# A change to a kernel

A Trainium2 kernel in raw Bass. Each change is traced through the code before it is run; then its result is given, and at the end why.

## The inputs

From the reference program:

~~~python
kernel_name = 'mk_gnn_resnorm_d2_gnn_r32_80f83f'
~~~

The reference program's inputs, by name, type and shape:

~~~text
x: float32 [3125, 16]
src: int32 [100000]
dst: int32 [100000]
edge_attr_8: float32 [100000, 8]
node_vec1: float32 [3125, 1]
L0_gnn_W_msg_tp: float32 [16, 8, 16]
L0_gnn_W_msg_lin: float32 [16, 16]
L0_gnn_W_upd_tp: float32 [16, 16, 16]
L0_gnn_W_upd_lin: float32 [16, 16]
L1_gnn_W1: float32 [64, 32]
L1_gnn_b1: float32 [64]
L1_gnn_W2: float32 [16, 64]
L1_gnn_b2: float32 [16]
~~~

## The kernel

This version passes the check below. Parts that the changes do not touch are left out, as marked.

~~~python
from contextlib import ExitStack
import concourse.bass as bass
from concourse import mybir
ALU = mybir.AluOpType
ACT = mybir.ActivationFunctionType
F32 = mybir.dt.float32
BF16 = mybir.dt.bfloat16
F16 = mybir.dt.float16
I16 = mybir.dt.int16
I32 = mybir.dt.int32
AX = mybir.AxisListType.X
EP = 125
CH = 16
# ... lines 14 to 16 left out
NB = 5
NA = 5
BLOCKS = NA * NB
WIN = 2
PADB = 32
LEAD = 6
STEPS = 4
# ... lines 24 to 31 left out
class Chain:
    def __init__(self, eng, sem, per_step=0):
        self.eng, self.sem, self.per, self.base, self.k = eng, sem, per_step, 0, 0
    def step(self, s):
        assert self.k in (0, self.per)
        self.base, self.k = s * self.per, 0
    def link(self, ins, between=None):
        self.k += 1
        ins.then_inc(self.sem, 1)
        if between is not None:
            between()
        self.eng.wait_ge(self.sem, self.base + self.k)
def run_tiles(eng, tiles, front, back):
# ... lines 45 to 48 left out
    with eng.Fori(3, tiles - 2, 2) as i:
# ... lines 50 to 53 left out
    front(tiles - 1, 1)
    back(tiles - 2, 0)
    back(tiles - 1, 1)
def run_steps(eng, tiles, step, depth):
    for t in range(LEAD):
        step(t, t)
    with eng.Fori(LEAD, tiles - STEPS + 1, STEPS) as i:
        for u in range(STEPS):
            step(i + u, LEAD + u)
    for t in range(tiles, tiles + depth):
# ... lines 64 to 66 left out
def live(t, j, tiles):
    return -1 if isinstance(t, int) and not 0 <= t - j < tiles else 0
def early(s, n):
    return isinstance(s, int) and s < n
def gnn_resnorm_kernel(nc, x, src, dst, dst_flat, edge_attr, w_msg_tp, w_msg_lin, w_upd_tp, w_upd_lin,
                       w1_t, b1, w2_t, b2, out):
    N, D = x.shape
# ... lines 74 to 76 left out
    S = E // (EP * CH)
    C = S * CH
    FULLB, TAIL = N // P, N % P
    KM = D * DE
    MW = PARTS * D + 2
# ... lines 82 to 90 left out
    assert S * EP * CH == E and S % 2 == 0 and (S - LEAD) % STEPS == 0 and KM == P and BLOCKS * P >= N and 2 * HID == P
    with ExitStack() as ctx:
        def sb(name, shape, dt=F32):
            return ctx.enter_context(nc.sbuf_tensor(name, shape, dt))
        def ps(name, shape):
            return ctx.enter_context(nc.psum_tensor(name, shape, F32))
        def sem(name):
            return ctx.enter_context(nc.semaphore(name))
        table_s = nc.dram_tensor("table_s", (BLOCKS * P, 2 * D), F32, kind="Internal").ap()
        dst16 = nc.dram_tensor("dst16", (E,), I16, kind="Internal").ap()
        table_d = nc.dram_tensor("table_d", (BLOCKS * P, 2 * D), F32, kind="Internal").ap()
        acc = ps("acc", [P, 3, 512])
        tp = ps("tp", [P, 2, 512])
        mm = ps("mm", [P, 2, 512])
        vv = ps("vv", [P, 512])
        iota_n = sb("iota_n", [P, NT], I16)
        iota_p = sb("iota_p", [P, 1], I32)
        part_id = sb("part_id", [P, 1])
        ident = sb("ident", [P, P])
        zeros = sb("zeros", [P, 512], BF16)
        w_msg = sb("w_msg", [P, D])
        w_upd = sb("w_upd", [P, 2, D])
        bd_msg = sb("bd_msg", [P, P])
        bd_upd = sb("bd_upd", [P, P])
        w1 = sb("w1", [P, 2, 2 * HID])
        w2 = sb("w2", [2 * HID, 2 * D])
        bias1 = sb("bias1", [2 * HID, 1])
        bias2 = sb("bias2", [PARTS, CH, 2, D])
        bias2_parts = sb("bias2_parts", [PARTS, CH, 2, D], BF16)
        ones_parts = sb("ones_parts", [PARTS, P], BF16)
        past_row = sb("past_row", [PARTS, 1])
        idx = [sb("src_idx", [EP, C], I32), sb("dst_idx", [EP, C], I32)]
        idx_now = sb("idx_now", [EP, 4, 2, CH], I32)
        within = [sb("src_within", [EP, C]), sb("dst_within", [EP, C])]
        within_win = within[1][:].bitcast(I16).rearrange("p (c t) -> p c t", t=2)
        TEP = TE + 4
        near_or_span = sb("near_or_span", [P, 2 * WIN * TEP], BF16)
        hot_t = near_or_span[:].rearrange("p (k w e) -> p k w e", k=2, w=WIN)
        in_span = [sb("src_in_span", [EP, C, NA, 2], BF16)[:],
                   near_or_span[0:EP, 0:C * NA * 2].rearrange("p (c a t) -> p c a t", a=NA, t=2)]
        xn = sb("xn", [P, BLOCKS, D])
        agg = sb("agg", [P, PADB, D])
        aggl = sb("aggl", [P, PADB, D])
        deg = sb("deg", [P, BLOCKS])
        dis = sb("dis", [P, BLOCKS])
        tmp = sb("tmp", [P, BLOCKS, D])
        tmp2 = sb("tmp2", [P, BLOCKS, D])
        stat = sb("stat", [P, BLOCKS])
        root = sb("root", [P, BLOCKS])
        inv = sb("inv", [P, BLOCKS])
        newton = sb("newton", [P, BLOCKS])
        x1 = sb("x1", [P, BLOCKS, D])
        xz = sb("xz", [P, BLOCKS, 3 * D])
        hot_space = sb("hot_space", [P, 2 * CH * NT], BF16)
        hots = hot_space[0:EP, :].rearrange("p (k c n) -> p k c n", k=2, c=CH)
# ... lines 146 to 149 left out
        fidx = space32[0:EP, 0:C]
        span = space32[0:EP, C:2 * C]
        dst_int = space32[0:EP, 2 * C:3 * C].bitcast(I32)
        dst_short = sb("dst_short", [EP, C], I16)
# ... lines 154 to 157 left out
        passed = space32[0:1, 3 * C:3 * C + S * (BLOCKS - 1)].rearrange("p (s b) -> p s b", s=S)
        base = sb("base", [1, S])
        near_row = sb("near_row", [1, S])
        base_i = sb("base_i", [1, S], I32)
        near = sb("near", [1, 1])
        near_i = sb("near_i", [1, 1], I32)
# ... lines 164 to 185 left out
        t1 = small_space[:, 4 * CH * D:6 * CH * D].rearrange("p (c t d) -> p c t d", c=CH, t=2)
        edge_space = sb("edge_space", [EP, 2 * CH * D * DE])
        outer = edge_space[:].rearrange("p (k c i j) -> p k c i j", k=2, c=CH, i=D)
        gath = edge_space[:].rearrange("p (k c f d) -> p k c f d", k=4, c=CH, f=4)
        outer_t = sb("outer_t", [P, 2, 512])
        msg = sb("msg", [EP, 2, CH, 2, D])
        rest = aggl[0:EP].rearrange("p (c w) d -> p c w d", c=CH)
        part_space = sb("part_space", [EP, max(2 * 2 * CH * YW, CH * MW)], BF16)
        parts = part_space[:, 0:CH * MW].rearrange("p (c m) -> p c m", m=MW)
# ... lines 195 to 205 left out
        sq = agg[0:EP].rearrange("p (c w) d -> p c w d", c=CH)
# ... lines 207 to 209 left out
        idx_in = sem("idx_in")
# ... lines 211 to 220 left out
        near_rows = [sem(f"near_rows{i}") for i in range(4)]
        tab_made = sem("tab_made")
# ... lines 223 to 248 left out
        idx2_placed = sem("idx2_placed")
# ... lines 250 to 256 left out
        part_made = sem("part_made")
        split_chain = sem("split_chain")
        prod_made = sem("prod_made")
        hot_made = sem("hot_made")
        dhot_made = sem("dhot_made")
        hot_used = sem("hot_used")
        prod_used = sem("prod_used")
        acc_zero = sem("acc_zero")
        acc_done = sem("acc_done")
        sums_out = sem("sums_out")
        node_pe = sem("node_pe")
        node_act = sem("node_act")
        node_dve = sem("node_dve")
        node_chain = sem("node_chain")
        table_ready = sem("table_ready")
        table_out = sem("table_out")
        rows2_in = [sem("rows2_in0"), sem("rows2_in1")]
        xt_pe = sem("xt_pe")
        xt_out = sem("xt_out")
        h_pe = sem("h_pe")
        h_out = sem("h_out")
# ... lines 278 to 283 stand in the diff
        hot2_made = sem("hot2_made")
        hot2_used = sem("hot2_used")
        prod2_used = sem("prod2_used")
        acc2_zero = sem("acc2_zero")
        acc2_done = sem("acc2_done")
        sums2_out = sem("sums2_out")
        out_ready = sem("out_ready")
        out_stored = sem("out_stored")
        x_lo = x[0:FULLB * P, :].rearrange("(h p) d -> p h d", p=P)
        out_lo = out[0:FULLB * P, :].rearrange("(h p) d -> p h d", p=P)
        N_WEIGHT_DMAS = 2 + 2 * 8 + 3 * 2 + 3 * 2
        block = ctx.enter_context(nc.Block())
        @block.sync
        def _(sp):
            sp.dma_start(idx[0][:], src).then_inc(idx_in, 16)
            sp.dma_start(idx[1][:], dst).then_inc(idx_in, 16)
            sp.dma_start(dst_int, dst_flat.rearrange("(p k) -> p k", p=EP)).then_inc(idx_in, 16)
            def load_attr(s, k):
                sp.dma_start(attr[:, k].rearrange("p c j -> p (c j)"),
                             edge_attr[bass.ds(s, 1)].rearrange("o p f -> (o p) f")).then_inc(attr_in[k], 16)
            load_attr(0, 0)
            load_attr(1, 1)
            sp.wait_ge(consts_ready, 1)
            sp.dma_start(xn[:, 0:FULLB, :], x_lo).then_inc(nodes_in, 16)
            sp.dma_start(xn[0:TAIL, FULLB, :], x[FULLB * P:N, :]).then_inc(nodes_in, 16)
            sp.dma_start(w_msg[:], w_msg_tp.rearrange("i j h -> (i j) h")).then_inc(weights_in, 16)
            sp.dma_start(w_upd[:], w_upd_tp.rearrange("(t i) h k -> (i h) t k", t=2)).then_inc(weights_in, 16)
            for g in range(8):
                r = slice(g * D, (g + 1) * D)
                sp.dma_start(bd_msg[r, r], w_msg_lin).then_inc(weights_in, 16)
                sp.dma_start(bd_upd[r, r], w_upd_lin).then_inc(weights_in, 16)
            for j in range(2):
                r = 2 * RW * j + D
                sp.dma_start(w1[r:r + 2 * D, j, 0:HID], w1_t).then_inc(weights_in, 16)
                sp.dma_start(w1[r:r + D, j, HID:2 * HID], w1_t[D:2 * D, :]).then_inc(weights_in, 16)
                sp.dma_start(w1[r + D:r + 2 * D, j, HID:2 * HID], w1_t[0:D, :]).then_inc(weights_in, 16)
            for g in range(2):
                sp.dma_start(w2[g * HID:(g + 1) * HID, g * D:(g + 1) * D], w2_t).then_inc(weights_in, 16)
# ... lines 322 to 326 left out
            def load_dst(s, k, landed_in):
                sp.dma_start(dst_all[:, k, :],
                             bcast(dst16.rearrange("(s e) -> s e", s=S)[bass.ds(s, 1), :], (P, TE))).then_inc(landed_in[k], 16)
            sp.wait_ge(near_known, 1)
            is_near = sp.value_load(near_i[0:1, 0:1], min_val=0, max_val=1)
            with sp.If(is_near == 1):
# ... lines 333 to 344 left out
                sp.dma_start(table_s.rearrange("(h p) f -> p h f", p=P), xz[:, :, 0:2 * D]).then_inc(table_out, 16)
# ... lines 346 to 349 left out
            with sp.Else():
# ... lines 351 to 355 left out
                sp.dma_start(table_s.rearrange("(h p) f -> p h f", p=P), xz[:, :, 0:2 * D]).then_inc(table_out, 16)
# ... lines 357 to 362 left out
        def _(pool):
            nc.gpsimd.iota(iota_n[:], [[1, NT]], base=0, channel_multiplier=0).then_inc(iota_made, 1)
            nc.gpsimd.iota(iota_p[:], [[0, 1]], base=0, channel_multiplier=1).then_inc(iota_made, 1)
            nc.gpsimd.iota(block_start[:], [[P, BLOCKS - 1]], base=P, channel_multiplier=0).then_inc(iota_made, 1)
            pool.wait_ge(idx_in, 48)
            def hold(signal, count):
                pool.wait_ge(signal, count)
                pool.sem_inc(pool_held, 1)
            def gather(rows, table, which, k, c, signal):
                nc.gpsimd.indirect_dma_start(
                    rows, None, table, bass.IndirectOffsetOnAxis(ap=idx_now[:, k, which, c:c + 1], axis=0)
                ).then_inc(signal, 16)
            def place_indices(which, s, k, copied, count):
                nc.gpsimd.tensor_copy(idx_now[:, k, which, :],
                                      idx[which][:, bass.ds(s * CH, CH)]).then_inc(copied, 1)
                hold(copied, count)
            def first_rows(s, k):
                if not early(s, 2):
                    hold(outer_made, s - 1)
                place_indices(1, s, k, idx_placed, s + 1)
                for c in range(CH):
# ... lines 384 to 410 stand in the diff
                with pool.Fori(2, S - 1, 2) as i:
                    first_rows(i, 0)
                    first_rows(i + 1, 1)
                pool.wait_ge(table_out, 32)
                second_rows(0, 0)
                second_rows(1, 1)
                with pool.Fori(2, S - 1, 2) as i:
                    second_rows(i, 0)
                    second_rows(i + 1, 1)
        @block.tensor
        def _(pe):
            T = nc.tensor
            def clear_acc(done):
                for bank in range(3):
                    ins = T.matmul(acc[:, bank, :], zeros[:, 0:P], zeros[:], start=True, stop=False,
                                   skip_group_check=True)
                ins.then_inc(done, 1)
            def find_windows():
                pe.wait_ge(ends_dve, 1)
                T.transpose(tp[0:2 * S, 0, 0:EP], ends[:].rearrange("p t s -> p (t s)"),
# ... lines 431 to 446 left out
            def messages(s, k, q, slot):
                pe.wait_ge(turned_out, s * Q + q + 1)
                if q == 0 and not early(s, 1 + slot):
                    pe.wait_ge(msg_made, s - slot)
                for j in range(QC):
                    c = q * QC + j
                    ins = T.matmul(mm[0:EP, k * slot, c * D:(c + 1) * D], outer_t[:, q % 2, j * EP:(j + 1) * EP],
# ... lines 454 to 482 left out
            def add_sources(s, k, chunks, onehot, products, made, onehots, done):
# ... lines 484 to 493 left out
                if chunks.stop == CH and done is not None:
                    ins.then_inc(done, 1)
            def near_first(t, r):
# ... lines 497 to 506 left out
                def add_if(first, last):
                    if 0 <= live(t, 4, S):
                        add_sources(t - 4, (r - 4) % 2, range(first, last), hots, prod, prod_made, hots_made, scattered)
# ... lines 510 to 527 left out
            def layer_rows(s, slot, q, banks, arrived):
# ... lines 529 to 532 left out
                for j in range(2):
                    c = q * QC + 2 * j
                    ins = T.transpose(tp[:, q % banks, j * EP:(j + 1) * EP],
                                      gath[:, slot, c:c + 2].rearrange("p c f d -> p (c f d)"), ident[0:EP, 0:EP])
# ... lines 537 to 558 left out
            def near_second(t, r):
                s = t - 2
                def arrived():
                    pe.wait_ge(near_rows[(r - 2) % 4], landed(s, (r - 2) % 4, CH, 4))
# ... lines 563 to 575 left out
                def add(first, last):
# ... lines 577 to 579 left out
                    add_sources(s4, k4, range(first, last), hots2, prod2, prod2_made, hots2_made, None)
                    if first == 0 and not early(s4, 1):
                        pe.wait_ge(wtile_out, s4)
                    for c in range(first, last):
# ... lines 584 to 617 left out
            def back(s, k):
                pe.wait_ge(prod_made, s + 1)
                for c in range(CH):
# ... lines 621 to 626 left out
                    for b in range(NB):
                        ins = T.matmul(acc[:, 2, GW + b * NA:GW + (b + 1) * NA],
                                       dhot[:, c % 4, b * P:(b + 1) * P],
                                       in_span[1][:, bass.ds(s * CH + c, 1), :, 0].rearrange("p o a -> p (o a)"),
# ... lines 631 to 658 left out
            def turn_and_apply(source, weights, ready, first):
# ... lines 660 to 664 left out
                pe.wait_ge(node_act, first)
# ... lines 666 to 723 left out
        def _(act):
# ... lines 725 to 730 left out
            def out_messages(s, k, slot):
                act.wait_ge(msg_pe, s * Q + Q)
                if not early(s, 2):
                    act.wait_ge(part_made, s - 1)
                A.activation(msg[:, k].rearrange("p c t d -> p (c t d)")[:, 0:CH * D],
                             mm[0:EP, k * slot, 0:CH * D], ACT.Silu,
                             scale=float(KM) ** -0.5).then_inc(msg_made, 1)
            def place_window(s, k, width, picked_by, count, made):
                if not early(s, 2):
                    act.wait_ge(picked_by, count)
                first = act.value_load(base_i[0:1, bass.ds(s, 1)], min_val=0, max_val=BLOCKS - 1)
                A.activation(win_tab[:, k, :, 0:width],
                             rows_tab[:].rearrange("p b t r -> p b (t r)")[:, bass.ds(first, WIN), 0:width],
                             ACT.Copy).then_inc(made, 1)
            def near_first(t, r):
# ... lines 746 to 760 left out
                if 0 <= live(t, 0, S):
                    act.wait_ge(hot_t_made, WIN * (t + 1))
                    for w in range(WIN):
                        if not (early(t, 1) and w == 0):
                            act.wait_ge(counted, WIN * t + w)
                        A.activation(count_junk, hot_t[:, r % 2, w, 0:TE], ACT.Copy,
                                     accum_out=counts[:, bass.ds(t, 1), w]).then_inc(counted, 1)
# ... lines 768 to 772 left out
            def relu(s, q, banks):
                act.wait_ge(h_pe, s * Q + q + 1)
                if not (early(s, 1) and q < 2):
                    act.wait_ge(v_pe, s * Q + q - 1)
                A.activation(h[:, q % 2, 0:QC * EP], mm[:, q % banks, 0:QC * EP], ACT.Relu,
                             bias=bias1[:, 0:1]).then_inc(h_out, 1)
            def copy_vectors(s, k):
                act.wait_ge(v_pe, (s + 1) * Q)
                if not early(s, 2):
                    act.wait_ge(msg2_made, s - 1)
                A.activation(v[:, k].rearrange("p c t d -> p (c t d)"), vv[0:EP, :], ACT.Copy).then_inc(v_out, 1)
                A.activation(vsq[:, k].rearrange("p c t d -> p (c t d)"), vv[0:EP, :], ACT.Square).then_inc(v_out, 1)
            def near_second(t, r):
                if 0 <= live(t, 0, S):
                    place_window(t, r % 2, PARTS * RW, picked2_pe, t - 1, win_tab2_made)
                if 0 <= live(t, 2, S):
                    for q in range(Q):
                        copy_rows(t - 2, q, 1)
                        relu(t - 2, q, 1)
                    copy_vectors(t - 2, (r - 2) % 2)
# ... lines 793 to 799 stand in the diff
                    act.wait_ge(scattered2, t - 4 + 1)
                    if not early(t - 4, 1):
                        act.wait_ge(wsum_added, t - 4)
                    A.activation(wtile[:], mm[:, 1, 0:WIN * YW], ACT.Copy, scale=1.0 / Z_SCALE).then_inc(wtile_out, 1)
            def front2(s, k):
                copy_rows(s, 0, 2)
                copy_rows(s, 1, 2)
                relu(s, 0, 2)
                copy_rows(s, 2, 2)
                relu(s, 1, 2)
                copy_rows(s, 3, 2)
                relu(s, 2, 2)
                relu(s, 3, 2)
                copy_vectors(s, k)
            def out_messages_two(s, k):
                for q in range(Q):
                    copy_turned(s, q)
                out_messages(s, k, 1)
            def none(s, k):
                pass
# ... lines 820 to 845 left out
            with act.If(is_near == 1):
                act.wait_ge(tab_made, 1)
# ... lines 848 to 852 left out
                act.wait_ge(tab_made, 2)
                run_steps(act, S, near_second, 4)
                copy_sums(acc2_done, sums2_out, 1.0 / Z_SCALE)
            with act.Else():
                run_tiles(act, S, out_messages_two, none)
                copy_sums(acc_done, sums_out)
                node_update()
                run_tiles(act, S, front2, none)
                copy_sums(acc2_done, sums2_out, 1.0 / Z_SCALE)
            act.wait_ge(root_asked, 2)
            give_root(stat)
        @block.vector
        def _(dve):
            V = nc.vector
            ch = Chain(dve, setup)
            link = ch.link
            V.memset(zeros[:], 0.0)
            V.memset(xn[:], 0.0)
            V.memset(agg[:], 0.0)
            V.memset(aggl[:], 0.0)
            V.memset(bd_msg[:], 0.0)
            V.memset(bd_upd[:], 0.0)
            V.memset(w1[:], 0.0)
            V.memset(w2[:], 0.0)
            V.memset(ones_row[:], 1.0)
            V.memset(ones_parts[:], 1.0)
            V.memset(rows_tab[:], 0.0)
            link(V.memset(parts, 1.0))
            dve.wait_ge(iota_made, 3)
            link(V.tensor_copy(part_id[:], iota_p[:]))
            link(V.tensor_scalar(ident[:], iota_n[:, 0:P], part_id[:, 0:1], None, ALU.is_equal))
            V.tensor_scalar(part_id[:], part_id[:], 1.0, None, ALU.mult).then_inc(consts_ready, 1)
            dve.wait_ge(consts_ready, 1)
            dve.wait_ge(idx_in, 48)
            V.tensor_copy(dst_short[:], dst_int).then_inc(dst16_made, 1)
            def place(which):
                link(V.tensor_copy(fidx, idx[which][:]))
                link(V.tensor_scalar(span, fidx, float(NT), None, ALU.is_ge))
                for a in range(2, NA):
                    link(V.scalar_tensor_tensor(out=span, in0=fidx, scalar=float(NT * a), in1=span,
                                                op0=ALU.is_ge, op1=ALU.add))
                link(V.scalar_tensor_tensor(out=within[which][:], in0=span, scalar=-float(NT), in1=fidx,
                                            op0=ALU.mult, op1=ALU.add))
                for twice in range(2):
                    ins = V.tensor_tensor(in_span[which][:, :, :, twice],
                                          bcast(iota_n[0:EP, 0:NA].unsqueeze(1), (EP, C, NA)),
                                          bcast(span.unsqueeze(2), (EP, C, NA)), ALU.is_equal)
                link(ins)
            link(V.tensor_copy(fidx, idx[1][:]))
            tiles_of = fidx.rearrange("p (s c) -> p s c", c=CH)
            link(V.tensor_reduce(ends[:, 0, :], tiles_of, AX, ALU.min))
            link(V.tensor_reduce(ends[:, 1, :], tiles_of, AX, ALU.max))
            V.tensor_scalar(ends[:, 1, :], ends[:, 1, :], -1.0, None, ALU.mult).then_inc(ends_dve, 1)
            dve.wait_ge(ends_pe, 1)
            V.tensor_reduce(end_col[:], tp[0:2 * S, 0, 0:EP], AX, ALU.min).then_inc(ends_dve, 1)
            dve.wait_ge(ends_pe, 2)
            link(V.tensor_copy(end_row[:].rearrange("p t s -> p (t s)"), tp[0:1, 1, 0:2 * S]))
            link(V.tensor_tensor(passed, bcast(end_row[:, 0, :].unsqueeze(2), (1, S, BLOCKS - 1)),
                                 bcast(block_start[:].unsqueeze(1), (1, S, BLOCKS - 1)), ALU.is_ge))
            link(V.tensor_reduce(base[:], passed, AX, ALU.add))
            link(V.tensor_copy(base_i[:], base[:]))
            link(V.scalar_tensor_tensor(out=near_row[:], in0=base[:], scalar=float(P), in1=end_row[:, 1, :],
                                        op0=ALU.mult, op1=ALU.add))
            link(V.tensor_scalar(near_row[:], near_row[:], -float(WIN * P), None, ALU.is_gt))
            link(V.tensor_reduce(near[:], near_row[:], AX, ALU.min))
            for w in range(WIN):
                ins = V.tensor_scalar(base_row[:, :, w], base[:], float(w), None, ALU.add)
            ins.then_inc(ends_dve, 1)
            dve.wait_ge(ends_dve, 3)
            V.tensor_copy(near_i[:], near[:]).then_inc(near_known, 1)
            dve.wait_ge(ends_pe, 3)
            link(V.tensor_scalar(window[:].rearrange("p s w -> p (s w)"), mm[:, 0, 0:S * WIN], float(P), None,
                                 ALU.mult))
            for twice in range(2):
                ins = V.tensor_tensor(within_win[:, :, twice].rearrange("p (s c) -> p s c", c=CH), tiles_of,
                                      bcast(window[0:EP, :, 0].unsqueeze(2), (EP, S, CH)), ALU.subtract)
            link(ins)
            link(V.tensor_scalar(window[:].rearrange("p s w -> p (s w)"), window[:].rearrange("p s w -> p (s w)"),
                                 part_id[:, 0:1], None, ALU.add))
# ... lines 932 to 939 stand in the diff
                schain.step(s)
                dve.wait_ge(msg_made, s + 1)
                m = msg[:, k].rearrange("p c t d -> p (c t d)")[:, 0:CH * D].rearrange("p (c d) -> p c d", c=CH)
                rst = rest.rearrange("p c t d -> p (c t d)")[:, 0:CH * D].rearrange("p (c d) -> p c d", c=CH)
                if not early(s, 1):
                    dve.wait_ge(prod_made, s)
# ... lines 946 to 953 stand in the diff
            def spread(target, which, s, source, width):
                full = (EP, CH, NA, width // 2, 2)
                return V.tensor_tensor(
                    target.rearrange("p c a (m t) -> p c a m t", t=2),
                    bcast(source.rearrange("p c (m t) -> p c m t", t=2).unsqueeze(2), full),
                    bcast(in_span[which][:, bass.ds(s * CH, CH), :, :].unsqueeze(3), full), ALU.mult)
            def make_outer(s, k):
                if not early(s, 2):
                    dve.wait_ge(turned_pe, (s - 1) * Q)
                V.tensor_tensor(outer[:, k], bcast(xj[:, k].unsqueeze(3), (EP, CH, D, DE)),
                                bcast(attr[:, k].unsqueeze(2), (EP, CH, D, DE)), ALU.mult).then_inc(outer_made, 1)
            def turned_onehots(s, k, arrived, picked, count, made):
                dve.wait_ge(arrived[k], landed(s, k, 1))
                if not early(s, 2):
                    dve.wait_ge(picked, count)
                    if made is hot_t_made:
                        dve.wait_ge(counted, WIN * (s - 1))
                for w in range(WIN):
                    V.tensor_scalar(hot_t[:, k, w, 0:TE], dst_all[:, k, :], window[:, bass.ds(s, 1), w], None,
                                    ALU.is_equal).then_inc(made, 1)
            class onehots_between:
# ... lines 975 to 979 left out
                def emit(self):
                    self.c += 1
                    return V.tensor_scalar(self.onehot[:, self.k, self.c - 1, :], iota_n[0:EP, :],
                                           within[0][:, bass.ds(self.s * CH + self.c - 1, 1)], None, ALU.is_equal)
                def rest(self, made):
# ... lines 985 to 987 left out
            xchain = Chain(dve, xj_chain, 1)
            def near_first(t, r):
                if 0 <= live(t, 0, S):
                    turned_onehots(t, r % 2, dst_in, picked_pe, 2 * (t - 1), hot_t_made)
                if 0 <= live(t, 1, S):
                    s, k = t - 1, (r - 1) % 2
                    xchain.step(s)
                    dve.wait_ge(attr_in[k], landed(s, k, 1))
                    dve.wait_ge(picked_out, 2 * (s + 1))
                    rows = picked.rearrange("p (c t d) -> p c t d", c=CH, t=PARTS)
                    if not early(s, 2):
                        dve.wait_ge(outer_made, s - 1)
                    xchain.link(V.tensor_tensor(xj[:, k], rows[:, :, 0, :], rows[:, :, 1, :], ALU.add))
                    V.tensor_tensor(xj[:, k], xj[:, k], rows[:, :, 2, :], ALU.add).then_inc(xj_made, 1)
                    dve.wait_ge(xj_made, s + 1)
                    make_outer(s, k)
                if 0 <= live(t, 3, S):
                    s, k = t - 3, (r - 3) % 2
                    if not early(s, 2):
                        dve.wait_ge(scattered, s - 1)
                    more = onehots_between(s, k, hots)
                    split_messages(s, k, more)
# ... lines 1010 to 1016 stand in the diff
                    hchain.link(ins, more)
                z = gath[:, slot][:, :, 0:4:3, :]
                m = msg[:, k]
                vk = v[:, k]
                lk(V.tensor_reduce(rnorm[:], vsq[:, k], AX, ALU.add))
                lk(V.tensor_scalar(rnorm[:], rnorm[:], UNIT_FLOOR ** 2, 0.5, ALU.max, ALU.mult))
                lk(V.reciprocal(rnorm[:], rnorm[:]))
                lk(V.tensor_tensor(sq, vk, z, ALU.mult))
# ... lines 1025 to 1031 stand in the diff
                lk(V.tensor_reduce(scal[:], sq, AX, ALU.add))
                lk(V.tensor_tensor(scal[:], scal[:], rnorm[:], ALU.mult))
                lk(V.tensor_tensor(sq, vk, bcast(scal[:].unsqueeze(3), full), ALU.mult))
                for w in range(2):
                    ins = V.tensor_tensor(m[:, :, w, :], t1[:, :, 1 - w, :], sq[:, :, w, :], ALU.subtract)
                ins.then_inc(msg2_made, 1)
                if more is not None:
                    more()
                dve.wait_ge(msg2_made, s + 1)
            def split_both(s, k, more):
                wchain.step(s)
                def lk(ins):
                    wchain.link(ins, more)
                m = msg[:, k]
# ... lines 1046 to 1053 stand in the diff
                if 0 <= live(t, 5, S):
                    s = t - 5
                    dve.wait_ge(wtile_out, s + 1)
                    first = dve.value_load(base_i[0:1, bass.ds(s, 1)], min_val=0, max_val=BLOCKS - 1)
                    there = wsum[:, bass.ds(first, WIN), :]
                    V.tensor_tensor(there, there, wtile[:].rearrange("p (w m) -> p w m", w=WIN),
                                    ALU.add).then_inc(wsum_added, 1)
                if 0 <= live(t, 3, S):
                    s, k, slot = t - 3, (r - 3) % 2, (r - 3) % 4
                    if not early(s, 2):
                        dve.wait_ge(scattered2, s - 1)
                    V.tensor_tensor(win_hot[:, k].rearrange("p c (n t) -> p c n t", t=2),
                                    bcast(iota_n[0:EP, 0:WIN * P].rearrange("p (n t) -> p n t", t=2).unsqueeze(1),
                                          (EP, CH, WIN * P // 2, 2)),
                                    bcast(within_win[:, bass.ds(s * CH, CH), :].unsqueeze(2), (EP, CH, WIN * P // 2, 2)),
                                    ALU.is_equal)
                    dve.wait_ge(near_rows[slot], landed(s, slot, CH, 4))
                    dve.wait_ge(picked2_out, s + 1)
                    dve.wait_ge(v_out, 2 * (s + 1))
                    more = onehots_between(s, k, hots2)
                    reflect(s, k, slot, more)
                    split_both(s, k, more)
                    spread(prod2[:, k], 0, s, parts2[:, k, 0], YW).then_inc(prod2_made, 1)
                    more.rest(hots2_made)
# ... lines 1078 to 1081 left out
            def back(s, k):
# ... lines 1083 to 1085 left out
                spread(prod[:, k], 0, s, parts, MW).then_inc(prod_made, 1)
                for c in range(CH):
                    if not (early(s, 1) and c < 4):
                        dve.wait_ge(hot_used, s * CH + c - 3)
                    V.tensor_scalar(dhot[:, c % 4, :], iota_n[0:EP, :], within[1][:, bass.ds(s * CH + c, 1)], None,
                                    ALU.is_equal)
                    V.tensor_scalar(hot[:, c % 4, :], iota_n[0:EP, :], within[0][:, bass.ds(s * CH + c, 1)], None,
# ... lines 1093 to 1095 left out
            def back2(s, k):
# ... lines 1097 to 1100 left out
                for w in range(2):
# ... lines 1102 to 1104 left out
                    for c in range(CH):
                        if not (early(s, 1) and w == 0 and c < 4):
                            dve.wait_ge(hot2_used, (2 * s + w) * CH + c - 3)
                        V.tensor_scalar(hot2[:, c % 4, :], iota_n[0:EP, :], within[w][:, bass.ds(s * CH + c, 1)], None,
                                        ALU.is_equal).then_inc(hot2_made, 1)
            def sum_parts(target, width, parts_in):
                for b in range(NB):
                    cols = sums[:, b // 2, (b % 2) * NA * width:(b % 2 + 1) * NA * width].rearrange(
                        "p (a m) -> p a m", a=NA)
                    at = target[:, b:BLOCKS:NB, :]
                    nl(V.tensor_tensor(at, cols[:, :, 0:D], cols[:, :, D:2 * D], ALU.add))
                    for i in range(2, parts_in):
                        nl(V.tensor_tensor(at, at, cols[:, :, i * D:(i + 1) * D], ALU.add))
            def inverse_root(value, target, turn):
                dve.wait_ge(root_given, turn)
                nl(V.reciprocal(target, root[:]))
                nl(V.tensor_tensor(newton[:], target, target, ALU.mult))
                nl(V.tensor_tensor(newton[:], newton[:], value, ALU.mult))
                nl(V.tensor_scalar(newton[:], newton[:], -0.5, 1.5, ALU.mult, ALU.add))
                nl(V.tensor_tensor(target, target, newton[:], ALU.mult))
            b3 = (P, BLOCKS, D)
            def layernorm(values, scratch, target, turn):
                nl(V.tensor_reduce(stat[:], values[:], AX, ALU.add))
                nl(V.tensor_scalar(stat[:], stat[:], 1.0 / D, None, ALU.mult))
                nl(V.tensor_tensor(values[:], values[:], bcast(stat[:].unsqueeze(2), b3), ALU.subtract))
                nl(V.tensor_tensor(scratch[:], values[:], values[:], ALU.mult))
                nl(V.tensor_reduce(stat[:], scratch[:], AX, ALU.add))
                V.tensor_scalar(stat[:], stat[:], 1.0 / D, NORM_EPS, ALU.mult, ALU.add).then_inc(root_asked, 1)
                dve.wait_ge(root_asked, turn - 1)
                inverse_root(stat[:], inv[:], turn)
                nl(V.tensor_tensor(target, values[:], bcast(inv[:].unsqueeze(2), b3), ALU.mult))
            def make_table(source, col):
                tab = rows_tab[:, 0:BLOCKS]
# ... lines 1138 to 1145 stand in the diff
                    nl(V.tensor_copy(bias2_parts[:], bias2[:]))
                    nl(V.tensor_scalar(past_row[:], part_id[0:PARTS, :], float(i), -1.0, ALU.is_ge, ALU.mult))
                    nl(V.scalar_tensor_tensor(out=bias2[:], in0=bias2_parts[:], scalar=past_row[:, 0:1], in1=bias2[:],
                                              op0=ALU.mult, op1=ALU.add))
                nl(V.tensor_copy(bias2_parts[:], bias2[:]))
                dve.wait_ge(sums_out, 3)
                sum_parts(agg, MW, PARTS)
                for b in range(NB):
                    cols = sums[:, b // 2, (b % 2) * GW:(b % 2 + 1) * GW].rearrange("p (a m) -> p a m", a=NA)
                    nl(V.tensor_tensor(deg[:, b:BLOCKS:NB].unsqueeze(2), cols[:, :, PARTS * D:PARTS * D + 1],
                                       in_degree(b), ALU.add))
                V.tensor_scalar(deg[:], deg[:], DEG_FLOOR, None, ALU.max).then_inc(node_dve, 1)
                dve.wait_ge(node_dve, 1)
                inverse_root(deg[:], dis[:], 1)
                dve.wait_ge(node_pe, 2)
                nl(V.tensor_scalar(aggl[:].rearrange("p b d -> p (b d)"), mm[:, 0, :], float(D) ** -0.5, None,
                                   ALU.mult))
                V.tensor_tensor(nouter, bcast(xn[:].unsqueeze(3), (P, BLOCKS, D, D)),
                                bcast(aggl[:, 0:BLOCKS, :].unsqueeze(2), (P, BLOCKS, D, D)),
                                ALU.mult).then_inc(node_dve, 1)
# ... lines 1166 to 1168 left out
                nl(V.tensor_scalar(tmp[:].rearrange("p b d -> p (b d)"), mm[:, 0, 0:BLOCKS * D], float(D) ** -0.5,
                                   None, ALU.mult))
                nl(V.scalar_tensor_tensor(out=tmp[:], in0=xn[:], scalar=2.0, in1=tmp[:], op0=ALU.mult, op1=ALU.add))
                layernorm(tmp, tmp2, x1[:], 2)
                nl(V.tensor_copy(xz[:, :, D:2 * D], x1[:]))
                nl(V.scalar_tensor_tensor(out=xz[:, :, 0:D], in0=x1[:], scalar=Z_SCALE,
                                          in1=bcast(dis[:].unsqueeze(2), b3), op0=ALU.mult, op1=ALU.mult))
                V.tensor_copy(xz[:, :, 2 * D:3 * D], xz[:, :, 0:D]).then_inc(table_ready, 1)
            def finish(extra):
                dve.wait_ge(sums2_out, 3)
                sum_parts(tmp2, YW, PARTS2)
                if extra:
                    for i in range(PARTS2):
                        nl(V.tensor_tensor(tmp2[:], tmp2[:], wsum[:, 0:BLOCKS, i * D:(i + 1) * D], ALU.add))
                nl(V.tensor_tensor(tmp2[:], tmp2[:], bcast(dis[:].unsqueeze(2), b3), ALU.mult))
                nl(V.tensor_tensor(tmp2[:], tmp2[:], x1[:], ALU.add))
                nl(V.tensor_scalar(tmp2[:], tmp2[:], 0.0, None, ALU.max))
                nl(V.tensor_tensor(tmp[:], tmp2[:], x1[:], ALU.add))
                layernorm(tmp, tmp2, tmp[:], 3)
                V.tensor_copy(stat[:], deg[:]).then_inc(out_ready, 1)
            is_near = dve.value_load(near_i[0:1, 0:1], min_val=0, max_val=1)
            dve.wait_ge(nodes_in, 32)
            with dve.If(is_near == 1):
                V.memset(hot_t[:, :, :, TE:TEP], 0.0)
                tab = rows_tab[:].rearrange("p b t r -> p b (t r)")[:, 0:BLOCKS]
# ... lines 1194 to 1201 stand in the diff
                dve.wait_ge(cnt_out, 2)
                dve.wait_ge(cnt_pe, 2)
                node_update(lambda b: tp[:, 1, b:BLOCKS:NB].unsqueeze(2))
                make_table(x1[:], 0)
                make_table(xz[:, :, 0:D], D)
                V.tensor_copy(stat[:], deg[:]).then_inc(tab_made, 1)
                run_steps(dve, S, near_second, 5)
                finish(True)
            with dve.Else():
                nch.k = 0
                place(1)
                run_tiles(dve, S, front, back)
                node_update(lambda b: sums[:, 2, GW + b * NA:GW + (b + 1) * NA].unsqueeze(2))
                run_tiles(dve, S, nothing, back2)
                finish(False)
_INS = [("x", "x"), ("src", "src"), ("dst", "dst"), ("dst", "dst_flat"), ("edge_attr_8", "edge_attr"),
        ("L0_gnn_W_msg_tp", "w_msg_tp"), ("L0_gnn_W_msg_lin", "w_msg_lin"),
        ("L0_gnn_W_upd_tp", "w_upd_tp"), ("L0_gnn_W_upd_lin", "w_upd_lin"),
        ("L1_gnn_W1", "w1_t"), ("L1_gnn_b1", "b1"), ("L1_gnn_W2", "w2_t"), ("L1_gnn_b2", "b2")]
def kernel(**inputs):
    import numpy as np
# ... lines 1223 to 1226 left out
    for given, name in _INS:
# ... lines 1228 to 1230 left out
        elif name in ("src", "dst"):
# ... lines 1232 to 1242 left out
~~~

## The check

Each version is built for the chip and then run in the instruction-level simulator with its race detector on. The run must end, and the outputs must be finite and agree with the reference within bounds. A version can fail by a data race, a semaphore race, a deadlock, NaN or inf, wrong values, a read of memory that it has not written, or a refusal by the build. The simulator fills memory that was never written with NaN and refuses most reads of bytes that still belong to an earlier tile.

## Change 1, to the kernel above

~~~diff
--- before.py
+++ after.py
@@ -278,6 +278,7 @@
         v_pe = sem("v_pe")
         v_out = sem("v_out")
         msg2_made = sem("msg2_made")
+        rows_read = sem("rows_read")
         house_chain = sem("house_chain")
         split2_chain = sem("split2_chain")
         prod2_made = sem("prod2_made")
@@ -384,27 +385,37 @@
                     gather(xj[:, k, c, :], x, 1, k, c, rows_in[k])
             def second_rows(s, k):
                 if not early(s, 2):
-                    hold(msg2_made, s - 1)
+                    hold(rows_read, s - 1)
                 place_indices(0, s, k, idx2_placed, s * 2 + 1)
                 place_indices(1, s, k, idx2_placed, s * 2 + 2)
                 for c in range(CH):
                     gather(gath[:, k, c, 0:2, :].rearrange("p a d -> p (a d)"), table_s, 0, k, c, rows2_in[k])
                     gather(gath[:, k, c, 2:4, :].rearrange("p a d -> p (a d)"), table_d, 1, k, c, rows2_in[k])
-            def source_rows(s, r):
+            def place_sources(s, tiles, copied):
+                nc.gpsimd.tensor_copy(
+                    idx_now[:, 0:tiles, 0, :],
+                    idx[0][:, bass.ds(s * CH, tiles * CH)].rearrange("p (t c) -> p t c", t=tiles)).then_inc(idx2_placed, STEPS)
+                hold(idx2_placed, copied)
+            def source_rows(s, r, at):
                 if not early(s, 4):
-                    hold(msg2_made, s - 3)
-                place_indices(0, s, r, idx2_placed, s + 1)
+                    hold(rows_read, s - 3)
                 for c in range(CH):
-                    gather(gath[:, r, c, 0:2, :].rearrange("p a d -> p (a d)"), table_s, 0, r, c, near_rows[r])
+                    gather(gath[:, r, c, 0:2, :].rearrange("p a d -> p (a d)"), table_s, 0, at, c, near_rows[r])
             pool.wait_ge(near_known, 1)
             is_near = pool.value_load(near_i[0:1, 0:1], min_val=0, max_val=1)
             with pool.If(is_near == 1):
                 pool.wait_ge(table_out, 16)
-                for s in range(LEAD):
-                    source_rows(s, s % 4)
+                first = LEAD % STEPS
+                place_sources(0, first, STEPS)
+                for s in range(first):
+                    source_rows(s, s % 4, s)
+                place_sources(first, STEPS, 2 * STEPS)
+                for u in range(STEPS):
+                    source_rows(first + u, (first + u) % 4, u)
                 with pool.Fori(LEAD, S - STEPS + 1, STEPS) as i:
+                    place_sources(i, STEPS, i - LEAD + 3 * STEPS)
                     for u in range(STEPS):
-                        source_rows(i + u, (LEAD + u) % 4)
+                        source_rows(i + u, (LEAD + u) % 4, u)
             with pool.Else():
                 first_rows(0, 0)
                 first_rows(1, 1)
@@ -793,7 +804,7 @@
                 if 0 <= live(t, 0, S):
                     act.wait_ge(picked2_pe, t + 1)
                     if not early(t, 4):
-                        act.wait_ge(msg2_made, t - 3)
+                        act.wait_ge(rows_read, t - 3)
                     A.activation(gath[:, r % 4, :, 2:4, :], tp[0:EP, 1, 0:CH * RW].rearrange("p (c f d) -> p c f d", c=CH, f=2),
                                  ACT.Copy).then_inc(picked2_out, 1)
                 if 0 <= live(t, 4, S):
@@ -932,8 +943,8 @@
             link(V.tensor_copy(base_col[:], mm[0:S * WIN, 1, 0:1]))
             link(V.tensor_scalar(select[:], iota_n[0:S * WIN, 0:BLOCKS], base_col[:, 0:1], None, ALU.is_equal))
             place(0)
-            schain = Chain(dve, split_chain, 4)
-            wchain = Chain(dve, split2_chain, 3)
+            schain = Chain(dve, split_chain, 3)
+            wchain = Chain(dve, split2_chain, 2)
             nch = Chain(dve, node_chain)
             nl = nch.link
             def split_messages(s, k, more=None):
@@ -946,8 +957,7 @@
                 schain.link(V.tensor_copy(parts[:, :, 0:D], m), more)
                 schain.link(V.tensor_tensor(rst, m, parts[:, :, 0:D], ALU.subtract), more)
                 schain.link(V.tensor_copy(parts[:, :, D:2 * D], rst), more)
-                schain.link(V.tensor_tensor(rst, rst, parts[:, :, D:2 * D], ALU.subtract), more)
-                V.tensor_copy(parts[:, :, 2 * D:3 * D], rst).then_inc(part_made, 1)
+                V.tensor_tensor(parts[:, :, 2 * D:3 * D], rst, parts[:, :, D:2 * D], ALU.subtract).then_inc(part_made, 1)
                 if more is not None:
                     more()
                 dve.wait_ge(part_made, s + 1)
@@ -1010,7 +1020,7 @@
                     spread(prod[:, k], 0, s, parts, MW).then_inc(prod_made, 1)
                     more.rest(hots_made)
             full = (EP, CH, 2, D)
-            hchain = Chain(dve, house_chain, 12)
+            hchain = Chain(dve, house_chain, 11)
             def reflect(s, k, slot, more):
                 hchain.step(s)
                 def lk(ins):
@@ -1025,7 +1035,10 @@
                 lk(V.tensor_reduce(scal[:], sq, AX, ALU.add))
                 lk(V.tensor_tensor(scal[:], scal[:], rnorm[:], ALU.mult))
                 lk(V.tensor_tensor(sq, vk, bcast(scal[:].unsqueeze(3), full), ALU.mult))
-                lk(V.tensor_tensor(t1, z, sq, ALU.subtract))
+                V.tensor_tensor(t1, z, sq, ALU.subtract).then_inc(rows_read, 1)
+                if more is not None:
+                    more()
+                dve.wait_ge(rows_read, s + 1)
                 for w in range(2):
                     ins = V.tensor_tensor(sq[:, :, w, :], vk[:, :, w, :], t1[:, :, 1 - w, :], ALU.mult)
                 lk(ins)
@@ -1046,8 +1059,7 @@
                 def part(i):
                     return parts2[:, k, :, :, i * D:(i + 1) * D].rearrange("p w c d -> p c w d")
                 lk(V.tensor_copy(part(0), m))
-                lk(V.tensor_tensor(rest, m, part(0), ALU.subtract))
-                lk(V.tensor_copy(part(1), rest))
+                lk(V.tensor_tensor(part(1), m, part(0), ALU.subtract))
             def near_second(t, r):
                 if 0 <= live(t, 0, S):
                     turned_onehots(t, r % 2, dst2_in, picked2_pe, t - 1, hot_t2_made)
@@ -1138,8 +1150,7 @@
                 nl(V.tensor_copy(tab[:, :, 0, col:col + D], source))
                 nl(V.tensor_tensor(tmp2[:], source, tab[:, :, 0, col:col + D], ALU.subtract))
                 nl(V.tensor_copy(tab[:, :, 1, col:col + D], tmp2[:]))
-                nl(V.tensor_tensor(tmp2[:], tmp2[:], tab[:, :, 1, col:col + D], ALU.subtract))
-                nl(V.tensor_copy(tab[:, :, 2, col:col + D], tmp2[:]))
+                nl(V.tensor_tensor(tab[:, :, 2, col:col + D], tmp2[:], tab[:, :, 1, col:col + D], ALU.subtract))
             def node_update(in_degree):
                 dve.wait_ge(weights_in, 16 * N_WEIGHT_DMAS)
                 for i in range(1, PARTS):
@@ -1194,8 +1205,7 @@
                 nl(V.tensor_copy(tab[:, :, 0:D], xn[:]))
                 nl(V.tensor_tensor(tmp2[:], xn[:], tab[:, :, 0:D], ALU.subtract))
                 nl(V.tensor_copy(tab[:, :, D:2 * D], tmp2[:]))
-                nl(V.tensor_tensor(tmp2[:], tmp2[:], tab[:, :, D:2 * D], ALU.subtract))
-                V.tensor_copy(tab[:, :, 2 * D:3 * D], tmp2[:]).then_inc(tab_made, 1)
+                V.tensor_tensor(tab[:, :, 2 * D:3 * D], tmp2[:], tab[:, :, D:2 * D], ALU.subtract).then_inc(tab_made, 1)
                 run_steps(dve, S, near_first, 3)
                 dve.wait_ge(counted, WIN * S)
                 V.memset(wsum[:], 0.0).then_inc(cnt_out, 1)
~~~

### Trace

1. Hunks in order.
- A semaphore `rows_read` is added.
- Pool: `second_rows` and `source_rows` hold on `rows_read` instead of `msg2_made`. `place_sources` copies indices for 2 or 4 tiles into `idx_now[:, 0:tiles, 0, :]` and increments `idx2_placed` by 4. The gathers take an index slot `at` apart from the row slot `r`.
- ACT: the copy into `gath[:, r % 4, :, 2:4, :]` waits on `rows_read`.
- DVE chains: `schain` 4 to 3, `wchain` 3 to 2, `hchain` 12 to 11.
- `split_messages`: the third part is written directly by the subtraction, in BF16.
- `reflect`: the `t1` instruction increments `rows_read`, calls `more()`, then waits.
- `split_both`: part 1 is written directly.
- `make_table` and the first table (`tab_made`): part 2 is written directly, without the `tmp2` step.

2. Chain counts. `split_messages` now links `tensor_copy(parts[:, :, 0:D], m)`, the `rst` subtraction and the second copy: 3, equal to the new constant. `split_both` links part 0 and part 1: 2. `reflect` links reduce, scale, reciprocal, `sq` (4), reduce, mult, `sq` (7), the `ins` of the w loop (8), reduce, mult, `sq` (11). `Chain.step` asserts `self.k in (0, self.per)`, and base s*11 matches 11 increments per tile. Closed.

3. Are the direct BF16 subtractions correct? Previously `rst` was overwritten with the fp32 difference and then rounded to BF16. Now VectorE forms the same difference in fp32 and rounds on output. The Trainium skill says VectorE computes in fp32 internally. The inputs, `rst` and the earlier part, are each complete through `schain.link` or `nl` waits. The values of parts 0, 1 and 2 are unchanged. All operands are in SBUF; out and in1 are disjoint columns of `parts`. In `split_both`, `m` is complete by `wait_ge(msg2_made, s + 1)` and part 0 by its link. No value is lost.

4. Waits that belonged to removed links. `part_made` still follows the third part, and `wait_ge(part_made, s + 1)` precedes `spread(prod...)`. ACT overwrites `msg[:, k]` after `part_made >= s - 1`; its last read is the `rst` subtraction, before that increment. `tab_made` 1 follows the last table write; the earlier ones pass through `nl`. `make_table` ends in `nl`, and `tab_made` 2 comes later. `nch` has no fixed per-step count, and the far branch sets `nch.k = 0`. Closed.

5. Does `rows_read` free `gath` too early? It is read by the PE transposes in `layer_rows`, by `sq = vk * z`, and by `t1 = z - sq`. After `t1`, the printed lines read `vk`, `t1`, `sq`, `scal`, `rnorm`: no `z`. The PE reads precede `v_out`, and DVE waits `v_out >= 2 * (s + 1)` before `reflect`. Tile 4 refills slot 0 on `rows_read >= 1`, after tile 0's `t1`. Tile 6: `>= 3`, tile 2 read. ACT at t = 4 waits for 1 likewise. In the far path, s = 2 waits for 1. `t1` lives in `small_space`, not in `edge_space`. Closed by `then_inc(rows_read, 1)` on `t1` itself.

6. Can `rows_read` deadlock or be ambiguous? Only `reflect` increments it, once per tile on DVE, in one of the two exclusive branches. The wait `rows_read >= s + 1` is on the instruction just issued. `more()` runs between, as `Chain.link` did. The number of calls falls by one in each split, and `more.rest` follows; its body is left out. `msg2_made` still gets one increment per tile, for `copy_vectors`.

7. `idx2_placed`. First call: 4, wait 4. Second: 8, wait 8. Loop at i = 6: 12, wait 6 - 6 + 12 = 12. At i = 10: 16, wait 16. At i = S - 4: the increment makes S + 2, and the wait is S - 4 - 6 + 12 = S + 2. The far branch uses increments of 1 with 2s + 1 and 2s + 2. Is an increment of 4 from a compute instruction legal? The Trainium skill's overview lists increments of 16 for DMA and 1 for compute; the printed material does not show a builder check on a larger one. This remains a small build risk.

8. Index slices. `first` = 6 % 4 = 2. `place_sources(0, 2, 4)` fills slots 0 and 1 from columns 0:32. `place_sources(2, 4, 8)` fills slots 0..3 from 32:96, tiles 2..5. The gathers use rows (2+u) % 4 and index u. At i = 6: columns 96:160, rows (6+u) % 4 = 2, 3, 0, 1. Last: (S-4)*16 to S*16 = C. Shapes are [125, t, 16] on both sides, int32. Right tile, right slot, in bounds.

9. Are the indices overwritten while a gather still needs them? The second `place_sources` writes slots 0 and 1 immediately after the 32 gathers of tiles 0 and 1 were issued, with no wait on `near_rows`. At i = 6, the last hold was `rows_read >= 2`, so gathers of tiles 2..5 can be in flight when slots 0..3 are rewritten. Formerly, tile s waited for tile s-4's consumption first, which implied landing.

10. Who reads the indices? In the Trainium skill's DMA page, a gather issued from GpSimd has its descriptors computed by Q7 code on the Pool engine, and the SDMA engines only drain rings of finished addresses. Thus index bytes are consumed by the Pool instruction, and in-flight data movement does not need them. The copy follows on the same queue. The GPSIMD page warns that consecutive Pool instructions are not a barrier between cores: a core could write its 16 partitions while the descriptor cores still read them. That is a real chip risk; the page measures the read-after-write form. If the detector charges the index read to the DMA until completion, this is a race at the second `place_sources`. If it charges it to Pool in program order, it is not.

11. Read after write of the indices: `hold(idx2_placed, copied)` waits for each copy before its gathers. Row semaphores: tile s+4 adds to `near_rows[r]` only after `rows_read >= s + 1`, hence after DVE waited for tile s to land. Closed.

12. Weighing. Numbers, counts and buffer release hold. The riskiest new access is the overwrite of `idx_now` behind issued gathers. What covers it is descriptor generation inside the earlier Pool instruction, not a semaphore, so a data race stays the main alternative; the increment of 4 comes next. The forecast is a narrow pass.

Verdict before the run: it passes the check (chance of passing: 57 in 100).

### Result

The version failed with a data race.

~~~text
RaceCondition: Single-core race (core 0)
WRITE(idx_now) without proper synchronization with prior op READ(idx_now) that updates near_rows0 to 16, but this WRITE only waited on near_rows0 >= 0.
Prior Instruction I-234 :  PL DMACopy out=[dt.float32@edge_space_set:[[4096, 125], [1, 32]]] in=[dt.float32@table_s_set:[[32, 3200], [1, 32]], dt.int32@idx_now_set:[[128, 125], [1, 1]], R[Pool_last_index_232]] queue=qPoolDynamic mode=Copy oob_is_err=True cce_op=AluOpType.bypass single_packet=False ant_dge_precooked=False  update:S[near_rows0]+=16
Current Instruction I-328 :  PL TensorCopy out=[dt.int32@idx_now_set:[[128, 125], [32, 4], [1, 16]]] in=[dt.int32@src_idx_set+32:[[800, 125], [1, 64]]]  update:S[idx2_placed]+=4
~~~

## Why change 1 failed

Another version passed the same check. Against the failing version (the hunks that bear on the fault; 4 others are left out):

~~~diff
--- before.py
+++ after.py
@@ -279,6 +279,7 @@
         v_out = sem("v_out")
         msg2_made = sem("msg2_made")
         rows_read = sem("rows_read")
+        sources_placed = sem("sources_placed")
         house_chain = sem("house_chain")
         split2_chain = sem("split2_chain")
         prod2_made = sem("prod2_made")
@@ -391,31 +392,21 @@
                 for c in range(CH):
                     gather(gath[:, k, c, 0:2, :].rearrange("p a d -> p (a d)"), table_s, 0, k, c, rows2_in[k])
                     gather(gath[:, k, c, 2:4, :].rearrange("p a d -> p (a d)"), table_d, 1, k, c, rows2_in[k])
-            def place_sources(s, tiles, copied):
-                nc.gpsimd.tensor_copy(
-                    idx_now[:, 0:tiles, 0, :],
-                    idx[0][:, bass.ds(s * CH, tiles * CH)].rearrange("p (t c) -> p t c", t=tiles)).then_inc(idx2_placed, STEPS)
-                hold(idx2_placed, copied)
-            def source_rows(s, r, at):
+            def source_rows(s, r):
                 if not early(s, 4):
-                    hold(rows_read, s - 3)
+                    hold(sources_placed, s - 2)
                 for c in range(CH):
-                    gather(gath[:, r, c, 0:2, :].rearrange("p a d -> p (a d)"), table_s, 0, at, c, near_rows[r])
+                    gather(gath[:, r, c, 0:2, :].rearrange("p a d -> p (a d)"), table_s, 0, r, c, near_rows[r])
             pool.wait_ge(near_known, 1)
             is_near = pool.value_load(near_i[0:1, 0:1], min_val=0, max_val=1)
             with pool.If(is_near == 1):
+                pool.wait_ge(sources_placed, 1)
                 pool.wait_ge(table_out, 16)
-                first = LEAD % STEPS
-                place_sources(0, first, STEPS)
-                for s in range(first):
-                    source_rows(s, s % 4, s)
-                place_sources(first, STEPS, 2 * STEPS)
-                for u in range(STEPS):
-                    source_rows(first + u, (first + u) % 4, u)
+                for s in range(LEAD):
+                    source_rows(s, s % 4)
                 with pool.Fori(LEAD, S - STEPS + 1, STEPS) as i:
-                    place_sources(i, STEPS, i - LEAD + 3 * STEPS)
                     for u in range(STEPS):
-                        source_rows(i + u, (LEAD + u) % 4, u)
+                        source_rows(i + u, (LEAD + u) % 4)
             with pool.Else():
                 first_rows(0, 0)
                 first_rows(1, 1)
@@ -1039,6 +1031,8 @@
                 if more is not None:
                     more()
                 dve.wait_ge(rows_read, s + 1)
+                if more is not None and not (isinstance(s, int) and s + 4 >= S):
+                    V.tensor_copy(idx_now[:, slot, 0, :], idx[0][:, bass.ds((s + 4) * CH, CH)]).then_inc(sources_placed, 1)
                 for w in range(2):
                     ins = V.tensor_tensor(sq[:, :, w, :], vk[:, :, w, :], t1[:, :, 1 - w, :], ALU.mult)
                 lk(ins)
@@ -1207,6 +1201,8 @@
                 nl(V.tensor_copy(tab[:, :, D:2 * D], tmp2[:]))
                 V.tensor_tensor(tab[:, :, 2 * D:3 * D], tmp2[:], tab[:, :, D:2 * D], ALU.subtract).then_inc(tab_made, 1)
                 run_steps(dve, S, near_first, 3)
+                V.tensor_copy(idx_now[:, :, 0, :],
+                              idx[0][:, 0:4 * CH].rearrange("p (k c) -> p k c", k=4)).then_inc(sources_placed, 1)
                 dve.wait_ge(counted, WIN * S)
                 V.memset(wsum[:], 0.0).then_inc(cnt_out, 1)
                 dve.wait_ge(cnt_out, 2)
~~~

The write is I-328, the copy of the second `place_sources(first, STEPS, 2 * STEPS)`. Its output covers 4 slots of 16 indices, and its source starts at `src_idx_set+32`, the column of tile 2. The read is I-234, the gather that takes `near_rows0` to 16: the first gather of tile 0, reading the first column of slot 0.

The first `place_sources` fills slots 0 and 1, then 32 gathers are issued. The second rewrites slots 0 to 3 with no wait on `near_rows`, hence "only waited on near_rows0 >= 0". The deciding rule comes from the message: the gather's index read stays open until its semaphore count is waited for. Queue order on Pool does not close it.

In the repair, DVE makes the copies. In `reflect` the copy into `idx_now[:, slot, 0, :]` stands after `dve.wait_ge(near_rows[slot], landed(s, slot, CH, 4))`, so tile s has landed. Pool's `hold(sources_placed, s - 2)` matches 1 initial increment plus s - 3 from tiles 0 to s - 4. That is a real ordering, hence a cure.

Chip harm is unclear. The Trainium skill's GPSIMD page says consecutive Pool instructions are no barrier between cores, and a pair of cores builds the descriptors. It measures only the read after write, and does not say when a gather's indices are read.

The trace in hindsight. Step 9 found the exact place: the second `place_sources` "writes slots 0 and 1 immediately after the 32 gathers", with no wait on `near_rows`. Step 10 then talked it away. It assumed that "index bytes are consumed by the Pool instruction", which the DMA page does not state for the index operand, though it called the core warning "a real chip risk" and rightly left a race open if the detector charges the index read to the DMA. Step 12 rested the pass on this.

The printed code showed the protection being lost. `source_rows` formerly held on `msg2_made` at s - 3 before `place_indices`, and DVE raises that only after its wait on `near_rows[slot]`. Each new copy precedes the holds that would cover the slots it rewrites. At i = 6 the last hold was `rows_read >= 2`, so tiles 2 to 5 were exposed as well (not run).

The build risk of step 7 did not materialise: the message prints `update:S[idx2_placed]+=4` from a built program. The passing version no longer has `place_sources`.

To carry over. When index copies for gathers are batched or moved ahead of a hold, check that each rewritten index slot is preceded by a wait that implies the full completion count of the last gather that read it; issue order on the Pool queue does not satisfy this checker.
